# A change to a kernel

A Trainium2 kernel in raw Bass. Each change is traced through the code before it is run; then its result is given, and at the end why.

## The inputs

The reference program's inputs, by name, type and shape:

~~~text
x: float32 [16, 128, 128]
ctx_1024: float32 [16, 128, 128]
L0_xattn_Wq: float32 [16, 128, 64]
L0_xattn_Wk: float32 [16, 128, 64]
L0_xattn_Wv: float32 [16, 128, 64]
L0_xattn_Wo: float32 [1024, 128]
L0_ffn_w_gate: float32 [352, 128]
L0_ffn_w_up: float32 [352, 128]
L0_ffn_w_down: float32 [128, 352]
L1_xattn_Wq: float32 [128, 1024]
L1_xattn_Wk: float32 [128, 1024]
L1_xattn_Wv: float32 [128, 1024]
L1_xattn_Wk_ip: float32 [128, 1024]
L1_xattn_Wv_ip: float32 [128, 1024]
L1_xattn_Wo: float32 [1024, 128]
L1_xattn_bo: float32 [128]
L1_ffn_rw1: float32 [128, 512]
L1_ffn_rb1: float32 [512]
L1_ffn_rw2: float32 [512, 8]
L1_ffn_rb2: float32 [8]
L1_ffn_w1: float32 [8, 128, 512]
L1_ffn_b1: float32 [8, 512]
L1_ffn_w2: float32 [8, 512, 128]
L1_ffn_b2: float32 [8, 128]
~~~

## The kernel

This version passes the check below. Parts that the changes do not touch are left out, as marked.

~~~python
import math
from contextlib import ExitStack
import concourse.bass as bass
from concourse import mybir
ALU = mybir.AluOpType
ACT = mybir.ActivationFunctionType
AX_X = mybir.AxisListType.X
F32 = mybir.dt.float32
F32R = mybir.dt.float32r
I32 = mybir.dt.int32
U32 = mybir.dt.uint32
P = 128
B, S, D = 16, 128, 128
# ... lines 14 to 16 left out
GROUPS = B // PAIR
HB = 4
BLOCKS = H // HB
STEPS = BLOCKS * 2
# ... lines 21 to 26 left out
KT_HID = HID // P
# ... lines 28 to 38 left out
def build_program(nc, x, ctx_in, L0_Wq, L0_Wk, L0_Wv, L0_Wo, w_gate, w_up, w_down,
# ... lines 40 to 48 left out
    with keep:
        x_sb = sbuf("x_sb", [P, B, D])
        ctxT_hi = sbuf("ctxT_hi", [P, GROUPS, S, PAIR], F32R)
        ctxT_lo = sbuf("ctxT_lo", [P, GROUPS, S, PAIR], F32R)
# ... lines 53 to 158 left out
        pm_h = psum_banks(["pm_h0", "pm_h1"], mem)
        pm_y = psum_banks(["pm_y0", "pm_y1"], mem)
        pm_b, pm_l = psum_banks(["pm_b", "pm_l"], mem)
        pm_y += psum_banks(["pm_y2", "pm_y3"], mem)
        mem.close()
        s_x = [sem(f"x_loaded{q}") for q in range(QUADS)]
        s_ctx = [sem(f"ctx_loaded{q}") for q in range(QUADS)]
        s_w0 = [sem(f"w0_loaded{i}") for i in range(3)]
        s_big1 = sem("l1_raw_loaded")
        s_small = sem("small_loaded")
        s_wo0 = sem("l0_wo_loaded")
        s_const = sem("constants")
        s_split0_hi = sem("l0_hi_ready")
        s_split0_lo = sem("l0_lo_ready")
        s_ctxp = sem("ctx_transposed")
        s_ctx_hi = sem("ctx_hi_ready")
        s_ctx_lo = sem("ctx_lo_ready")
        s_split1 = sem("l1_split")
        s_fz = sem("ffn_pad_zeroed")
        s_fw = [sem(f"ffn_w_loaded{i}") for i in range(3)]
        s_bigm = sem("moe_raw_loaded")
        s_w2 = sem("w2_loaded")
        s_splitm = sem("moe_split")
        s_out = sem("out_stored")
        s_bc = [sem(f"gates_of_expert_loaded{e}") for e in range(E)]
# ... lines 184 to 191 stand in the diff
            def need(self):
                self.eng.wait_ge(self.sem, self.n)
            def link(self, ins):
                ins.then_inc(self.sem, 1)
                self.n = self.n + 1
                self.eng.wait_ge(self.sem, self.n)
        def wait_pos(eng, s, n):
            if not isinstance(n, int) or n > 0:
                eng.wait_ge(s, n)
        SS = {k: sem(k) for k in
              ("scores_ready", "masked", "shifted", "exp_ready", "sums_ready", "probs_ready", "pT_ready",
               "pT_copied", "heads_ready", "heads_copied", "out_ready", "x_updated", "q_ready", "k_ready",
               "v_ready", "q_copied", "k_copied", "v_copied", "ctx_staged", "max_ready", "sum_ready",
               "w_quant", "wT_ready", "w_hi", "w_lo", "centerA", "msA", "rstdA", "xq", "tA", "hiA", "loA", "gate",
               "tanh", "gate_read", "up", "h", "hq", "hT", "hT_copied", "down", "x_ffn", "centerC", "msC", "rstdC", "xnC",
               "tC", "hiC", "loC", "centerD", "msD", "rstdD", "xnD", "tD", "hiD", "loD")}
        NG = 2 * GROUPS
        SEGS = [[(0, S)], [(0, TEXT), (TEXT, S)]]
        def l1w(name):
            cols = slice(L1_W[name], L1_W[name] + INNER)
            return l1_hi[:, cols], l1_lo[:, cols]
        def l0w(i):
            return l0_hi[:, i, :], l0_lo[:, i, :]
# ... lines 215 to 245 stand in the diff
            nc.tensor.matmul(psum, hi[:, w_cols], act_lo, start=False, stop=False)
            return nc.tensor.matmul(psum, hi[:, w_cols], act_hi, start=False, stop=stop)
        def trunk_tensor(pe):
            def project_q(m, g, hb, lay):
                wait_pos(pe, SS["k_copied"], m)
                bank = ps_proj[(3 * hb + 1) % 2]
                for t in range(TILES):
                    cols = slice((hb * TILES + t) * P, (hb * TILES + t + 1) * P)
                    ins = three_pass(pe, bank[:, t * 256:(t + 1) * 256], WQ[lay], cols,
                                     xnT_hi[:, bass.ds(g * PAIR, PAIR), :], xnT_lo[:, bass.ds(g * PAIR, PAIR), :])
                ins.then_inc(SS["q_ready"], 1)
            def project_k(m, g, hb, lay):
                wait_pos(pe, SS["v_copied"], m - 1)
                bank = ps_proj[(3 * hb) % 2]
                for t in range(TILES):
                    cols = slice((hb * TILES + t) * P, (hb * TILES + t + 1) * P)
                    for (k0, k1), w in zip(SEGS[lay], WK[lay]):
                        ins = three_pass(pe, bank[:, t * 256 + k0 * PAIR:t * 256 + k1 * PAIR], w, cols,
                                         ctxT_hi[:, bass.ds(g, 1), k0:k1, :], ctxT_lo[:, bass.ds(g, 1), k0:k1, :])
                ins.then_inc(SS["k_ready"], 1)
            def project_v(m, G, hb, lay, last):
                if hb == 0:
                    pe.wait_ge(SS["ctx_staged"], G + 1)
                pe.wait_ge(SS["q_copied"], m + 1 + (not last))
                bank = ps_proj[(3 * hb) % 2]
                cols = slice(hb * HB * HD, (hb + 1) * HB * HD)
                for bb in range(PAIR):
                    dst = bank[:, bb * 256:(bb + 1) * 256]
                    n = 0
                    for i, (w_hi, w_lo) in enumerate(WV[lay]):
                        for st, w in ((st_lo, w_hi), (st_hi, w_lo), (st_hi, w_hi)):
                            ins = nc.tensor.matmul(dst, st[i][:, bb, :], w[:, cols], start=(n == 0),
                                                   stop=(n == 3 * len(SEGS[lay]) - 1))
                            n += 1
                ins.then_inc(SS["v_ready"], 1)
            def slot(s, n, a, c, d):
                if s == 2 and c is not None:
                    pe.wait_ge(SS["hq"], c + 1)
                    if a is not None:
                        pe.wait_ge(SS["loA"], a + 1)
                    for b in range(PAIR):
                        for t, (r0, rn) in enumerate(FT):
                            ins = nc.tensor.transpose(pf[b][0:rn, t * S:(t + 1) * S], silu_h[:, b, r0:r0 + rn],
                                                      ident[:, :])
                        ins.then_inc(SS["hT"], 1)
                if s == 0 and a is not None:
                    pe.wait_ge(SS["xq"], a + 1)
                    if isinstance(a, int) and a == 0:
# ... lines 294 to 300 stand in the diff
                if s == 3 and c is not None:
                    pe.wait_ge(SS["hT_copied"], PAIR * (c + 1))
                    for b in range(PAIR):
                        for t, (r0, rn) in enumerate(FT):
                            ins = nc.tensor.matmul(pf[1][:, b * D:(b + 1) * D], hqT[0:rn, b, t, :], dnT[0:rn, t, :],
                                                   start=(t == 0), stop=(t == len(FT) - 1))
                    ins.then_inc(SS["down"], 1)
                if s in (4, 6) and a is not None:
                    i = s // 2 - 2
                    if i == 0:
                        pe.wait_ge(SS["loA"], a + 1)
                        wait_pos(pe, SS["x_ffn"], a)
                    else:
                        pe.wait_ge(SS["gate_read"], a + 1)
                        wait_pos(pe, SS["loC"], a)
                    for b in range(PAIR):
                        dst = pf[b][:, 0:FF]
                        nc.tensor.matmul(dst, fqT_lo[:, b, :], guT_hi[:, i, :], start=True, stop=False)
                        nc.tensor.matmul(dst, fqT_hi[:, b, :], guT_lo[:, i, :], start=False, stop=False)
                        ins = nc.tensor.matmul(dst, fqT_hi[:, b, :], guT_hi[:, i, :], start=False, stop=True)
                    ins.then_inc(SS["gate"] if i == 0 else SS["up"], 1)
                if s == 5 and c is not None:
                    pe.wait_ge(SS["xnC"], c + 1)
                    if a is not None:
                        pe.wait_ge(SS["gate_read"], a + 1)
# ... lines 326 to 328 left out
                if s == 7 and d is not None:
# ... lines 330 to 332 left out
                    wait_pos(pe, SS["loD"], d)
                    for b in range(PAIR):
                        ins = nc.tensor.transpose(pf[0][:, b * S:(b + 1) * S], fz[:, b, :], ident[:, :])
                    ins.then_inc(SS["tD"], 1)
            def step(G, g, s, lay, prev, first=False, last=False, nxt=None, f=None):
                n = G * STEPS + s
                nxt = lay if nxt is None else nxt
                if s < STEPS:
                    hb, par = s // 2, s % 2
                    m = G * BLOCKS + hb
                    if par == 0:
                        pe.wait_ge(SS["q_copied"], m + 1)
                        pe.wait_ge(SS["k_copied"], m + 1)
                    if par == 0:
                        l2 = prev if s < 2 else lay
                        if l2 == 0:
                            wait_pos(pe, SS["masked"], n)
                        else:
                            wait_pos(pe, SS["shifted"], g * STEPS + s)
                        for t in range(TILES):
                            for bb in range(PAIR):
                                j = t * PAIR + bb
                                for half in range(2):
                                    rows = slice(HD * half, HD * half + HD)
                                    ins = nc.tensor.matmul(ps_scores[half][:, j * S:(j + 1) * S],
                                                           QT[hb % 2][rows, t, bb, :], KT[hb % 2][rows, t, bb, :],
# ... lines 359 to 366 stand in the diff
                    elif hb + 1 < BLOCKS:
                        project_q(m + 1, g, hb + 1, lay)
                        project_k(m + 1, g, hb + 1, lay)
                    elif not last:
                        if nxt != lay:
                            pe.wait_ge(s_split1, 2 * GROUPS)
                        if nxt == 1:
                            pe.wait_ge(SS["loC"], 1 if nxt != lay else g + 2)
                        project_q(m + 1, 0 if nxt != lay else g + 1, 0, nxt)
# ... lines 376 to 391 stand in the diff
                    pe.wait_ge(SS["pT_copied"], n - 2)
                    pe.wait_ge(SS["v_copied"], mr + 1)
                    wait_pos(pe, SS["x_updated"], mr)
                    for bb in range(PAIR):
                        for t in range(TILES):
                            for par in range(2):
                                i = t * 2 + par
                                ins = nc.tensor.matmul(
                                    ps_heads[par * HD:(par + 1) * HD, (bb * TILES + t) * S:(bb * TILES + t + 1) * S],
                                    V[hr % 2][:, bb, i * HD:(i + 1) * HD],
                                    probsT[(s - 4 + par) % 4][:, t * PAIR + bb, :], start=True, stop=True)
                    ins.then_inc(SS["heads_ready"], 1)
                if s % 2 == 1 and (s >= 5 or not first) and s < STEPS + 4:
                    mr = G * BLOCKS + (s - 5) // 2
                    hr = ((s - 5) // 2) % BLOCKS
                    lr = prev if s < 5 else lay
                    pe.wait_ge(SS["heads_copied"], mr + 1)
                    if first and s == 5:
                        pe.wait_ge(s_wo0, 16)
                    if isinstance(G, int) and G == GROUPS and s == 5:
                        pe.wait_ge(s_small, 16 * 8)
                    with_bias = hr == 0 and lr == 1
                    if with_bias:
                        nc.tensor.matmul(ps_heads[:, 0:PAIR * D], ones_row[:, :], bo2[:, :, :],
                                         start=True, stop=False, skip_group_check=True)
# ... lines 417 to 423 left out
                if last and s == 1:
# ... lines 425 to 432 left out
            trunk(pe, step)
            return slot
        def trunk_scalar(act):
# ... lines 436 to 457 left out
            def early_slot(s, n, a, c, d):
                if s == 2 and n is not None:
                    mean_square(n, 0, fx, "A")
                if s == 4 and c is not None:
                    mean_square(c, 1, fy, "C")
                if s == 6 and d is not None:
                    mean_square(d, 2, fz, "D")
            def slot(s, n, a, c, d):
                if s == 0 and a is not None:
                    act.wait_ge(SS["tA"], a + 1)
                    wait_pos(act, SS["up"], a)
                    nc.scalar.activation(fqT_hi[:, :, :].rearrange("p b s -> p (b s)"), pf[0][:, 0:PAIR * S],
                                         ACT.Copy).then_inc(SS["hiA"], 1)
                if s == 2 and c is not None:
                    for b in range(PAIR):
                        act.wait_ge(SS["hT"], PAIR * c + b + 1)
                        if b == 0:
                            wait_pos(act, SS["down"], c)
                        nc.scalar.activation(hqT[:, b, 0:2, :].rearrange("p t s -> p (t s)"),
                                             pf[b][:, 0:2 * S], ACT.Copy)
                        nc.scalar.activation(hqT[0:FT[2][1], b, 2, :], pf[b][0:FT[2][1], 2 * S:3 * S],
                                             ACT.Copy).then_inc(SS["hT_copied"], 1)
                if s == 4 and a is not None:
                    act.wait_ge(SS["gate"], a + 1)
                    wait_pos(act, SS["h"], a)
                    for b in range(PAIR):
                        ins = nc.scalar.activation(silu_h[:, b, :], pf[b][:, 0:FF], ACT.Tanh, scale=0.5)
                    ins.then_inc(SS["tanh"], 1)
                if s == 5 and c is not None:
                    high(c, pf[1], "C")
                if s == 7 and d is not None:
                    high(d, pf[0], "D")
            def step(G, g, s, lay, prev, first=False, last=False, nxt=None, f=None):
                n = G * STEPS + s
                if s < STEPS:
                    hb, par = s // 2, s % 2
# ... lines 494 to 500 stand in the diff
                    if par == 1:
                        act.wait_ge(SS["v_ready"], m + 1)
                        wait_pos(act, SS["heads_ready"], m - 1)
                        nc.scalar.activation(V[hb % 2][:, :, :].rearrange("p b d -> p (b d)"),
                                             ps_proj[(3 * hb) % 2][:, :], ACT.Copy).then_inc(SS["v_copied"], 1)
                    if lay == 0:
                        act.wait_ge(SS["max_ready"], n + 1)
                        for j in range(HB):
                            ins = nc.scalar.activation(scores[s % 4][:, j, :], scores[s % 4][:, j, :], ACT.Exp,
                                                       bias=neg_max[:, s % 4, 0, j:j + 1])
                    else:
                        act.wait_ge(SS["shifted"], g * STEPS + s + 1)
                        ins = nc.scalar.activation(scores[s % 4][:, :, :], scores[s % 4][:, :, :], ACT.Exp)
# ... lines 514 to 520 stand in the diff
                    nc.scalar.activation(probsT[(s - 2) % 4][:, :, :].rearrange("p h s -> p (h s)"),
                                         ps_pT[:, :], ACT.Copy).then_inc(SS["pT_copied"], 1)
                if s % 2 == 0 and (s >= 4 or not first) and s < STEPS + 4:
                    mr = G * BLOCKS + (s - 4) // 2
                    act.wait_ge(SS["heads_ready"], mr + 1)
                    wait_pos(act, SS["out_ready"], mr)
                    nc.scalar.activation(headsT[:, :, :, :].rearrange("p b t s -> p (b t s)"),
                                         ps_heads[:, :], ACT.Copy).then_inc(SS["heads_copied"], 1)
                if last and s == 1:
                    bias_copy(act)
                if s == STEPS - 1 and last:
                    nc.scalar.preload_act_table(ACT.Silu)
                if STEPS <= s < STEPS + KT_HID:
                    router_silu(act, 0, s - STEPS)
            nc.scalar.preload_act_table(ACT.Exp)
            copy_q(0, 0)
            copy_k(0, 0)
            trunk(act, step)
# ... lines 539 to 545 stand in the diff
                xs = x_sb[:, bass.ds(g * PAIR, PAIR), :]
                nc.vector.tensor_tensor(xs, ps_heads[:, 0:PAIR * D].rearrange("p (b d) -> p b d", b=PAIR), xs,
                                        ALU.add).then_inc(SS["x_updated"], 1)
            def over_keys(v, width):
                return v.rearrange("p (h a) -> p h a", a=1).broadcast_to([P, HB, width])
            def bc_d(v):
                return v.rearrange("p (b a) -> p b a", a=1).broadcast_to([P, PAIR, D])
            def bc_q(v):
                return v.rearrange("p (n a) -> p n a", a=1).broadcast_to([P, v.shape[-1], QB])
            def blocks(t, n):
                return t[:, 0:n].rearrange("p (n q) -> p n q", q=QB)
            def q_max(qs, src, n):
                chain.mark(nc.vector.tensor_reduce(qs[:, 2, 0:n // QB], src, AX_X, ALU.max,
                                                   apply_absolute_value=True))
            def q_inverse(qs, n):
                sc, inv, amax = (qs[:, i, 0:n // QB] for i in range(3))
                chain.need()
                chain.mark(nc.vector.tensor_scalar(sc, amax, 1.0 / 6.0, 1e-12, ALU.mult, ALU.max))
                chain.need()
                chain.mark(nc.vector.tensor_scalar(amax, sc, 1.0 + 2.0 ** -23, None, ALU.mult))
                chain.need()
                chain.mark(nc.vector.reciprocal(inv, amax))
            def q_divide(qs, dst, src):
                chain.need()
                chain.mark(nc.vector.tensor_tensor(dst, src, bc_q(qs[:, 1, 0:src.shape[1]]), ALU.mult))
            def q_exponent(xn, n):
                chain.need()
                chain.mark(nc.vector.tensor_scalar(q_c[:, 0:n].bitcast(I32), xn[:, 0:n].bitcast(I32), EXPONENT,
                                                   None, ALU.bitwise_and))
            def q_magic(n):
                chain.need()
                chain.mark(nc.vector.tensor_scalar(q_c[:, 0:n], q_c[:, 0:n], 1.0, MAGIC, ALU.max, ALU.mult))
            def q_round(xn, n):
                chain.need()
                chain.mark(nc.vector.tensor_tensor(xn[:, 0:n], xn[:, 0:n], q_c[:, 0:n], ALU.add))
            def q_back(xn, n):
                chain.need()
                chain.mark(nc.vector.tensor_tensor(xn[:, 0:n], xn[:, 0:n], q_c[:, 0:n], ALU.subtract))
            def q_scaled(qs, dst, src):
                chain.need()
                return nc.vector.tensor_tensor(dst, src, bc_q(qs[:, 0, 0:src.shape[1]]), ALU.mult)
            def quantise_weights(part):
                i, stage = divmod(part, 7)
# ... lines 589 to 610 left out
            def row_sums(which, xs):
                chain.mark(nc.vector.tensor_reduce(fmean[:, which, :], xs, AX_X, ALU.add))
            def center(which, dst, xs, name):
                chain.need()
# ... lines 615 to 631 left out
            def slot(s, part, n, a, c, d):
                at = (s, part)
                if n is not None:
                    if at == (1, 2):
                        row_sums(0, x_of(n))
                    if at == (1, 3):
# ... lines 638 to 640 left out
                    if at == (3, 0):
                        chain.mark(scale_rows(n, 0, fx, "A"))
                    if at == (3, 1):
                        chain.need()
                        q_max(q_scale[0], fxv, NX)
                    if at == (3, 2):
                        q_inverse(q_scale[0], NX)
                    if at == (3, 3):
                        q_divide(q_scale[0], fxv, fxv)
                    if at == (4, 0):
                        q_exponent(fx_flat, NX)
                    if at == (4, 2):
                        q_magic(NX)
                    if at == (4, 3):
                        q_round(fx_flat, NX)
                    if at == (5, 0):
                        q_back(fx_flat, NX)
                    if at == (5, 3):
                        q_scaled(q_scale[0], fxv, fxv).then_inc(SS["xq"], 1)
                if c is not None:
                    if at == (0, 1):
                        q_exponent(q_xn, NH)
                    if at == (0, 2):
                        q_magic(NH)
                    if at == (0, 3):
                        q_round(q_xn, NH)
                    if at == (1, 1):
                        q_back(q_xn, NH)
                    if at == (1, 2):
                        q_scaled(q_scale[1], hv, blocks(q_xn, NH)).then_inc(SS["hq"], 1)
                if a is not None and at == (0, 3):
# ... lines 672 to 675 left out
                if c is not None:
                    if at == (3, 2):
# ... lines 678 to 680 left out
                    if at == (3, 3):
                        dve.wait_ge(SS["x_ffn"], c + 1)
                    if at == (4, 0):
                        row_sums(1, x_of(c))
                        center(1, fy, x_of(c), "C")
                    if at == (4, 3):
                        scale_rows(c, 1, fy, "C").then_inc(SS["xnC"], 1)
                    if at == (5, 3):
                        low(c, pf[1], "C")
                if d is not None:
                    if at == (4, 3):
                        dve.wait_ge(SS["x_updated"], (GROUPS + d + 1) * BLOCKS)
                    if at == (5, 1):
                        row_sums(2, x_of(d))
                    if at == (5, 2):
                        center(2, fz, x_of(d), "D")
                    if at == (6, 2):
                        scale_rows(d, 2, fz, "D").then_inc(SS["xnD"], 1)
                    if at == (7, 3):
                        low(d, pf[0], "D")
                if a is not None:
                    if at == (4, 3):
# ... lines 703 to 707 left out
                    if at == (6, 3):
# ... lines 709 to 714 left out
                    if at == (6, 3):
                        dve.wait_ge(SS["h"], a + 1)
                    if at == (7, 0):
                        q_max(q_scale[1], hv, NH)
                    if at == (7, 1):
                        q_inverse(q_scale[1], NH)
                    if at == (7, 2):
# ... lines 722 to 731 left out
                for i, (k0, k1) in enumerate(SEGS[lay]):
                    ins = nc.vector.tensor_reduce(neg_max[:, s % 4, i, :], src[:, :, k0:k1], AX_X, ALU.max,
                                                  negate=True)
                ins.then_inc(SS["max_ready"], 1)
            def exp_sums(n, p4, lay):
                dve.wait_ge(SS["exp_ready"], n)
                for i, (k0, k1) in enumerate(SEGS[lay]):
                    ins = nc.vector.tensor_reduce(sums[:, p4, i, :], scores[p4][:, :, k0:k1], AX_X, ALU.add)
                ins.then_inc(SS["sum_ready"], 1)
            def invert_sums(n, p4, lay):
                dve.wait_ge(SS["sum_ready"], n)
                nc.vector.reciprocal(rsums[:, p4, 0:len(SEGS[lay]), :],
                                     sums[:, p4, 0:len(SEGS[lay]), :]).then_inc(SS["sums_ready"], 1)
            def shifted_scores(n, s):
                wait_pos(dve, SS["probs_ready"], n - 3)
                dve.wait_ge(SS["max_ready"], n + 1)
                for i, (k0, k1) in enumerate(SEGS[1]):
                    ins = nc.vector.tensor_tensor(scores[s % 4][:, :, k0:k1], bank_of(s % 2)[:, :, k0:k1],
                                                  over_keys(neg_max[:, s % 4, i, :], k1 - k0), ALU.add)
                ins.then_inc(SS["shifted"], 1)
            def step(G, g, s, lay, prev, first=False, last=False, nxt=None, f=None):
                n = G * STEPS + s
                def part(i):
                    if first and i > 0 and 2 + 3 * s + i < 21:
# ... lines 756 to 770 stand in the diff
                    exp_sums(n, p4, before)
                if s % 2 == 0 and (s >= 6 or not first) and s < STEPS + 5:
                    if s >= 6:
                        update_x(G * BLOCKS + (s - 6) // 2, g)
                    else:
                        update_x(G * BLOCKS + (s - 6) // 2, GROUPS - 1 if prev != lay else g - 1)
                if s < STEPS and s % 2 == 0:
                    if lay == 0:
                        masked_scores(n, s)
                        if has_sums:
                            invert_sums(n, p4, before)
                        masked_scores(n + 1, s + 1)
                        for par in range(2):
                            dve.wait_ge(SS["masked"], n + par + 1)
                            row_max(s + par, scores[(s + par) % 4][:, :, :], lay)
                    else:
                        dve.wait_ge(SS["scores_ready"], n + 1)
                        row_max(s, bank_of(0), lay)
                        if has_sums:
                            invert_sums(n, p4, before)
                        dve.wait_ge(SS["scores_ready"], n + 2)
                        row_max(s + 1, bank_of(1), lay)
                        for par in range(2):
                            shifted_scores(n + par, s + par)
                part(0)
                if has_sums and s % 2 == 1:
                    exp_sums(n, p4, before)
                part(1)
                if has_sums and (s % 2 == 1 or s >= STEPS):
                    invert_sums(n, p4, before)
                part(2)
                part(3)
            setup_vector(dve, quantise_weights)
            trunk(dve, step)
            for s in (5, 6):
                for i in range(4):
                    slot(s, i, None, None, None, GROUPS - 1)
            return slot
        def trunk_gpsimd(pool):
            def stage(G, g, lay):
                for i, (k0, k1) in enumerate(SEGS[lay]):
                    for st, src in ((st_hi, ctxT_hi), (st_lo, ctxT_lo)):
                        ins = nc.gpsimd.tensor_copy(st[i][:, :, k0:k1],
                                                    src[:, bass.ds(g, 1), k0:k1, :].rearrange("p g s b -> p (g b) s"))
                ins.then_inc(SS["ctx_staged"], 1)
            def rstd_of(g, which, name):
                pool.wait_ge(SS["ms" + name], g + 1)
                nc.gpsimd.tensor_tensor(frstd[:, which, :], fms[:, which, :], eps_sb[:, :],
                                        ALU.add).then_inc(SS["rstd" + name], 1)
                pool.wait_ge(SS["rstd" + name], 2 * g + 1)
                nc.gpsimd.tensor_tensor(frstd[:, which, :], frstd[:, which, :], minus_half[:, 0:PAIR],
                                        ALU.pow).then_inc(SS["rstd" + name], 1)
            def slot(s, n, a, c, d):
                if s == 2 and n is not None:
                    rstd_of(n, 0, "A")
                if s == 4 and c is not None:
                    rstd_of(c, 1, "C")
                if s == 6 and d is not None:
                    rstd_of(d, 2, "D")
# ... lines 830 to 836 stand in the diff
                    wait_pos(pool, SS["pT_ready"], n - 2)
                    for i, (k0, k1) in enumerate(SEGS[prev if s == 0 else lay]):
                        ins = nc.gpsimd.tensor_tensor(probs[(s - 1) % 2][:, :, k0:k1], scores[r][:, :, k0:k1],
                                                      rsums[:, r, i, :].rearrange("p (h a) -> p h a", a=1)
                                                      .broadcast_to([P, HB, k1 - k0]), ALU.mult)
                    ins.then_inc(SS["probs_ready"], 1)
                if lay == 0:
                    hi, lo, loaded, n_loads, split, per = l1_hi, l1_lo, s_big1, 5, s_split1, L1_COLS // GROUPS
                else:
                    hi, lo, loaded, n_loads, split, per = moe_hi, moe_lo, s_bigm, 2, s_splitm, MOE_COLS // GROUPS
                s_copy, s_low = ((1, 3), (5, 6))[lay]
                if s == s_copy:
                    if isinstance(g, int) and g == 0:
                        pool.wait_ge(loaded, 16 * n_loads)
                        if lay == 1:
                            pool.wait_ge(SS["x_updated"], GROUPS * BLOCKS)
                    cols = bass.ds(g * per, per)
                    nc.gpsimd.tensor_copy(hi[:, cols], big_raw[:, cols]).then_inc(split, 1)
                if s == s_low:
                    cols = bass.ds(g * per, per)
                    pool.wait_ge(split, 2 * g + 1)
                    nc.gpsimd.tensor_tensor(lo[:, cols], big_raw[:, cols], hi[:, cols].bitcast(F32),
                                            ALU.subtract).then_inc(split, 1)
                if s == STEPS - 1 and not last:
                    pool.wait_ge(SS["v_ready"], (G + 1) * BLOCKS)
                    if nxt != lay:
                        for st in (st_hi, st_lo):
                            nc.gpsimd.memset(st[0][:, :, TEXT:S].bitcast(F32), 0.0)
                            nc.gpsimd.memset(st[1][:, :, 0:TEXT].bitcast(F32), 0.0)
                    stage(G + 1, 0 if nxt != lay else g + 1, nxt)
            stage(0, 0, 0)
            trunk(pool, step)
            slot(6, None, None, None, GROUPS - 1)
# ... lines 870 to 876 left out
        def bias_transpose(pe):
            nb = E * KT_HID + KT_HID
            pe.wait_ge(s_small, 16 * 8)
            pe.wait_ge(SS["loC"], GROUPS)
# ... lines 881 to 885 left out
        def router_tile(pe, q, k):
            if isinstance(q, int) and q == 0:
                pe.wait_ge(s_splitm, 2 * GROUPS)
                pe.wait_ge(SS["shifted"], GROUPS * STEPS)
# ... lines 890 to 893 left out
        def router_silu(act, q, k):
            if isinstance(q, int) and q == 0:
# ... lines 896 to 900 left out
        def moe_tensor(pe, slot):
# ... lines 902 to 909 left out
            pe.wait_ge(SS["x_updated"], NG * BLOCKS)
# ... lines 911 to 913 left out
            for q in range(2, QUADS):
                if q == QUADS - 1:
                    pe.wait_ge(SS["loD"], GROUPS)
                for k in range(KT_HID):
                    router_tile(pe, q, k)
                    router_logits(q - 1, k)
                    if q == 2 and k == 0:
                        slot(7, None, None, None, GROUPS - 1)
            def first(q, e, k):
# ... lines 923 to 926 left out
            def second(q, e, k):
                pe.wait_ge(MS["e_lo"], (q * E + e) * KT_HID + k + 1)
                if isinstance(q, int) and q == 0 and k == 0:
# ... lines 930 to 958 left out
            def experts(q, is_first=False):
                for i in range(TILES_E):
                    if is_first and i < 2:
                        pe.wait_ge(MS["r_silu"], QUADS * KT_HID - 1 + i)
                    first(q, i // KT_HID, i % KT_HID)
# ... lines 964 to 977 left out
            with pe.Fori(1, QUADS) as q:
# ... lines 979 to 982 left out
        def moe_scalar(act, slot):
            for k in range(KT_HID):
                router_silu(act, 1, k)
            for q in range(2, QUADS):
                for k in range(KT_HID):
                    router_silu(act, q, k)
                    if q == 2 and k == 0:
                        slot(7, None, None, None, GROUPS - 1)
            def experts(q, first=False):
                for e in range(E):
                    for k in range(KT_HID):
                        i = (q * E + e) * KT_HID + k
                        act.wait_ge(MS["eh"], i + 1)
                        if first and e == 0:
# ... lines 997 to 1005 left out
            with act.Fori(1, QUADS) as q:
                experts(q)
        def moe_gpsimd(pool):
            pool.wait_ge(s_w2, 16)
            pool.wait_ge(SS["v_ready"], NG * BLOCKS)
# ... lines 1011 to 1017 left out
        def moe_vector(dve, slot):
            for q in range(QUADS):
# ... lines 1020 to 1024 left out
                if q == 0:
                    slot(7, 3, None, None, None, GROUPS - 1)
            chain = Chain(dve, "m_chain")
# ... lines 1028 to 1041 left out
            def gate_values():
                dve.wait_ge(MS["exp"], 1)
                chain.link(nc.vector.tensor_scalar(gate_p[:, 0, :], gate_p[:, 1, :], 1.0, None, ALU.add))
                chain.link(nc.vector.reciprocal(gate_p[:, 2, :], gate_p[:, 0, :]))
                chain.link(nc.vector.tensor_tensor(gate_p[:, 3, :], gate_p[:, 1, :], gate_p[:, 2, :], ALU.mult))
# ... lines 1047 to 1049 left out
                for c in range(TOPK):
                    chain.link(nc.vector.tensor_tensor(
                        pick[:, c, :, :], over_e(idx_f[:, :, c]),
                        iota_e[:, :].rearrange("p (a e) -> p a e", a=1).broadcast_to([P, B, E]), ALU.is_equal))
                    chain.link(nc.vector.tensor_tensor(pick[:, c, :, :], pick[:, c, :, :], over_e(gate_p[:, 2 + c, :]),
# ... lines 1055 to 1092 left out
            GATE_LAG = 4
            FIRST = {0: 15, 1: 16, 2: 17, 3: 19}
            TILES_E = E * KT_HID
            def terms(q, i, first):
                for e in range(E):
                    at = FIRST[e] if first and e in FIRST else (e + 1) * KT_HID - 1 + GATE_LAG
                    if e > 0 and i == at + 1:
                        add(q, e)
                for e in range(E):
                    at = FIRST[e] if first and e in FIRST else (e + 1) * KT_HID - 1 + GATE_LAG
                    if i == at:
                        gate(q, e)
            def experts(q, first=False):
                for i in range(TILES_E):
                    low(q, i // KT_HID, i % KT_HID)
                    if first and i == 1:
                        gate_top()
                    if first and i == 2:
                        gate_indices()
                    if first and i == 5:
                        gate_values()
                    if first and i in (9, 12, 15, 18):
                        gates_copy((i - 9) // 3)
                    if not first:
# ... lines 1117 to 1121 left out
                    terms(q, i, first)
            FINISH = 10
            experts(0, True)
            with dve.Fori(1, QUADS) as q:
# ... lines 1126 to 1244 left out
        def _(sp):
# ... lines 1246 to 1272 left out
            sp.wait_ge(s_split1, 2 * GROUPS)
# ... lines 1274 to 1276 left out
            sp.wait_ge(SS["loC"], GROUPS)
# ... lines 1278 to 1286 left out
            with sp.Fori(1, QUADS) as q:
# ... lines 1288 to 1330 left out
        def _(dve):
            dve.wait_ge(s_const, 3)
            slot = trunk_vector(dve)
            dve.wait_ge(s_small, 16 * 8)
            moe_vector(dve, slot)
# ... lines 1336 to 1355 left out
~~~

## The check

Each version is built for the chip and then run in the instruction-level simulator with its race detector on. The run must end, and the outputs must be finite and agree with the reference within bounds. A version can fail by a data race, a semaphore race, a deadlock, NaN or inf, wrong values, a read of memory that it has not written, or a refusal by the build. The simulator fills memory that was never written with NaN and refuses most reads of bytes that still belong to an earlier tile.

## Change 1, to the kernel above

~~~diff
--- before.py
+++ after.py
@@ -184,8 +184,6 @@
         class Chain:
             def __init__(self, eng, name):
                 self.eng, self.sem, self.n = eng, sem(name), 0
-            def rebase(self, n):
-                self.n = n
             def mark(self, ins):
                 ins.then_inc(self.sem, 1)
                 self.n = self.n + 1
@@ -215,31 +213,26 @@
         WQ = [l0w(0), l1w("Wq")]
         WK = [[l0w(1)], [l1w("Wk"), l1w("Wk_ip")]]
         WV = [[l0w(2)], [l1w("Wv"), l1w("Wv_ip")]]
-        def groups_of(G, g):
-            if isinstance(G, int):
-                return {k: v if 0 <= v < GROUPS else None
-                        for k, v in (("n", G - GROUPS + 3), ("a", G - GROUPS + 2), ("c", G - GROUPS + 1), ("d", G - GROUPS - 1))}
-            return {"n": g + 3, "a": g + 2, "c": g + 1, "d": g - 1}
+        FFN_FROM, FFN_TO = 2 * STEPS, (NG - 1) * STEPS - 4
+        def ffn_at(N):
+            idle = {"s": None, "n": None, "a": None, "c": None, "d": None}
+            if FFN_FROM <= N < FFN_TO:
+                u, before = (N - FFN_FROM) * 4 // 5, (N - FFN_FROM - 1) * 4 // 5
+                if u == before:
+                    return idle
+                F = u // STEPS
+                return {"s": u % STEPS, "n": F if F < GROUPS else None, "a": F - 1 if 0 <= F - 1 < GROUPS else None,
+                        "c": F - 2 if 0 <= F - 2 < GROUPS else None, "d": F - 6 if F >= 6 else None}
+            for d, at in ((4, FFN_TO), (5, FFN_TO + 4), (6, FFN_TO + 10), (7, FFN_TO + 16)):
+                if at <= N < at + 4:
+                    return {**idle, "s": 4 + N - at, "d": d}
+            return idle
         def trunk(eng, step):
-            for s in range(STEPS):
-                step(0, 0, s, 0, 0, first=True, f=groups_of(0, 0))
-            with eng.Fori(1, GROUPS - 3) as g:
-                for s in range(STEPS):
-                    step(g, g, s, 0, 0, f={"n": None, "a": None, "c": None, "d": None})
-            for G in range(GROUPS - 3, GROUPS):
-                for s in range(STEPS):
-                    step(G, G, s, 0, 0, nxt=G // (GROUPS - 1), f=groups_of(G, G))
-            for s in range(STEPS):
-                step(GROUPS, 0, s, 1, 0, f=groups_of(GROUPS, 0))
-            for s in range(STEPS):
-                step(GROUPS + 1, 1, s, 1, 1, f=groups_of(GROUPS + 1, 1))
-            with eng.Fori(2, GROUPS - 3) as g:
-                for s in range(STEPS):
-                    step(g + GROUPS, g, s, 1, 1, f=groups_of(g + GROUPS, g))
-            for G in range(NG - 3, NG):
-                for s in range(STEPS if G < NG - 1 else STEPS + 5):
-                    f = groups_of(G if s < STEPS else NG, 0)
-                    step(G, G - GROUPS, s, 1, 1, last=G == NG - 1, f=f)
+            for G in range(NG):
+                last = G == NG - 1
+                for s in range(STEPS + 5 if last else STEPS):
+                    step(G, G % GROUPS, s, G // GROUPS, 1 if G > GROUPS else 0, first=G == 0, last=last,
+                         nxt=1 if G >= GROUPS - 1 else 0, f=ffn_at(G * STEPS + s))
         def three_pass(pe, psum, w, w_cols, act_hi, act_lo, start=True, stop=True):
             hi, lo = w
             nc.tensor.matmul(psum, lo[:, w_cols], act_hi, start=start, stop=False)
@@ -294,7 +287,7 @@
                         pe.wait_ge(SS["w_lo"], 2)
                         pe.wait_ge(SS["w_hi"], 3)
                     wait_pos(pe, SS["h"], a)
-                    wait_pos(pe, SS["loD"], a - 3)
+                    wait_pos(pe, SS["loD"], a - 5)
                     for b in range(PAIR):
                         ins = nc.tensor.transpose(pf[0][:, b * S:(b + 1) * S], fx[:, b, :], ident[:, :])
                     ins.then_inc(SS["tA"], 1)
@@ -359,8 +352,8 @@
                                                            start=True, stop=True)
                                     if j == HB - 1:
                                         ins.then_inc(SS["scores_ready"], 1)
-                if s % STEPS in (1, 4):
-                    slot(s % STEPS, **f)
+                if f["s"] in (1, 4):
+                    slot(**f)
                 if s < STEPS:
                     if par == 1:
                         project_v(m, G, hb, lay, last and hb == BLOCKS - 1)
@@ -376,16 +369,16 @@
                         project_k(m + 1, 0 if nxt != lay else g + 1, 0, nxt)
                 if first:
                     weights_transpose(pe, s)
-                if s % STEPS in (0, 3, 5, 6, 7):
-                    slot(s % STEPS, **f)
+                if f["s"] in (0, 3, 5, 6, 7):
+                    slot(**f)
                 if (s >= 2 or not first) and s - 2 < STEPS:
                     pe.wait_ge(SS["probs_ready"], n - 1)
                     wait_pos(pe, SS["pT_copied"], n - 2)
                     for j in range(HB):
                         ins = nc.tensor.transpose(ps_pT[:, j * S:(j + 1) * S], probs[s % 2][:, j, :], ident[:, :])
                     ins.then_inc(SS["pT_ready"], 1)
-                if s % STEPS == 2:
-                    slot(s % STEPS, **f)
+                if f["s"] == 2:
+                    slot(**f)
                 if s % 2 == 0 and (s >= 4 or not first) and s < STEPS + 4:
                     mr = G * BLOCKS + (s - 4) // 2
                     hr = ((s - 4) // 2) % BLOCKS
@@ -494,7 +487,7 @@
                     m = G * BLOCKS + hb
                     if par == 0 and (hb + 1 < BLOCKS or not last):
                         copy_q(m + 1, (hb + 1) % BLOCKS)
-                early_slot(s % STEPS, **f)
+                early_slot(**f)
                 if s < STEPS:
                     if par == 0 and (hb + 1 < BLOCKS or not last):
                         copy_k(m + 1, (hb + 1) % BLOCKS)
@@ -514,7 +507,7 @@
                     ins.then_inc(SS["exp_ready"], 1)
                 if first:
                     weights_high(act, s)
-                slot(s % STEPS, **f)
+                slot(**f)
                 if (s >= 2 or not first) and s - 2 < STEPS:
                     act.wait_ge(SS["pT_ready"], n - 1)
                     wait_pos(act, SS["heads_ready"], G * BLOCKS + (s - 6) // 2 + 1)
@@ -539,7 +532,7 @@
             early_slot(6, None, None, None, GROUPS - 1)
             return slot
         def trunk_vector(dve):
-            chain, count = Chain(dve, "t_chain"), {}
+            chain = Chain(dve, "t_chain")
             def update_x(mr, g):
                 dve.wait_ge(SS["out_ready"], mr + 1)
                 wait_pos(dve, SS["x_updated"], mr)
@@ -756,15 +749,7 @@
                         quantise_weights(2 + 3 * s + i)
                     if first and i == 0:
                         weights_low(dve, s)
-                    slot(s % STEPS, i, **f)
-                if s == 0:
-                    if isinstance(G, int) and G == GROUPS + 1:
-                        count["before"] = chain.n
-                    if not isinstance(G, int) and lay == 1:
-                        count["first"], count["round"] = chain.n, chain.n - count["before"]
-                        chain.rebase((g - 2) * count["round"] + count["first"])
-                    if isinstance(G, int) and G == NG - 3:
-                        chain.rebase(count["first"] + (GROUPS - 5) * count["round"])
+                    slot(part=i, **f)
                 p4, before = (s - 1) % 4, prev if s == 0 else lay
                 has_sums = (s >= 1 or not first) and s - 1 < STEPS
                 if has_sums and s % 2 == 0:
@@ -830,7 +815,7 @@
             def step(G, g, s, lay, prev, first=False, last=False, nxt=None, f=None):
                 n = G * STEPS + s
                 nxt = lay if nxt is None else nxt
-                slot(s % STEPS, **f)
+                slot(**f)
                 if (s >= 1 or not first) and s - 1 < STEPS:
                     r = (s - 1) % 4
                     pool.wait_ge(SS["sums_ready"], n)
~~~

### Trace

**Step 1, hunks in order.**
- `Chain.rebase` is removed.
- `groups_of` becomes `ffn_at(N)`, with its own slot number `s`. The trunk is fully unrolled over `G` in 0..15, without `Fori`.
- PE slot 0: the `loD` threshold goes from `a - 3` to `a - 5` (guards `pf[0]`).
- PE slot calls are selected by `f["s"]`, in three positions.
- Scalar `early_slot(**f)` and `slot(**f)`.
- Vector: `count` and the rebases are removed; `slot(part=i, **f)`.
- Pool `slot(**f)`.

**Step 2, sizes.** `B` = 16 with 8 groups gives `NG` = 16. Slots 0..7 and the old `s % STEPS` selection give `STEPS` = 8 and `BLOCKS` = 4 (inferred, since the line of `H` is left out). `FFN_FROM` = 16 and `FFN_TO` = 15·8−4 = 116. The last group has 13 steps, so N ends at 132.

**Step 3, is every slot visited once?** With x = N−16, u = 4x//5.
- x = 0: u = 0, before = −1, active. x = 1: u = 0, idle. x = 2, 3, 4, 5: u = 1, 2, 3, 4. x = 6: idle.
- x = 99 gives u = 79, so F runs 0..9 with all eight slots.
- n = 0..7 at F 0..7, a = 0..7 at F 1..8, c = 0..7 at F 2..9, d = 0..3 at F 6..9.
- The tail has d = 4 at 116..119, d = 5 at 120..123, d = 6 at 126..129, and d = 7 slot 4 at 132.
- Slots 5, 6 and 7 of d = 7 are the calls after the trunk, as before. Nothing is lost or doubled, so every count is reached.

**Step 4, unrolled arguments.** G = 7: lay 0, nxt 1. G = 8: g 0, lay 1, prev 0. G = 9: prev 1. G = 15: last. All equal the former calls. `isinstance(g, int) and g == 0` was true before at G = 0 and 8, and is true now at the same two. `isinstance(a, int) and a == 0` still fires at F = 1.

**Step 5, the removed rebase.** It corrected `chain.n` for a loop traced once. Every instruction is now traced once, so `chain.n` is the true count. Whether left-out MoE lines call `rebase` is not visible; the printed uses there are `chain.link`.

**Step 6, does the FFN read x before layer 0 wrote it?** The FFN starts much earlier. Group 0's last layer-0 update is mr = 3 at G = 1, s = 4, N = 12. `row_sums(0, x_of(0))` sits at N = 18. At N = 16 `update_x` runs mr = 5 with `wait_pos(dve, SS["x_updated"], mr)`, so 5 ≥ 4 was awaited. For n = 7 the read is at N = 88, the last update at N = 68. Closed for all n.

**Step 7, does phase C overwrite xnT still needed by layer 0?** `high(c, pf[1], "C")` presumably writes the normalised input of group c. Its step is 10c+43. Layer 0 projects group c by about 8c+4. For c = 0 that is 43 against 4, for c = 7, 113 against 60. PE issues the C transposes later than those projections. The Trainium skill's TensorE page says matmuls complete in program order, so the transposes' semaphore covers the reads.

**Step 8, is C in time for layer 1?** PE waits `loC` ≥ g+2 in the even step s = 6, at N = 70+8g. The producer for c = g+1 is at 10g+53. g = −1 (the transition, N = 62): 43. g = 6: 113 against 118. The margin shrinks but stays positive. `x_ffn` of c at 10c+40 also precedes the layer-1 updates of c, which start at 8c+70: 110 against 126 for c = 7.

**Step 9, D and its own-queue wait.** DVE waits `x_updated` ≥ (8+d+1)·4 on a semaphore it raises itself, so a too-early slot would hang.
- d = 0: wait at N = 81, update at 76.
- d = 3: 111, 100. d = 4: 116, 108. d = 5: 120, 116. d = 6: 126, 124.
- d = 7: both at N = 132, value 64; `update_x` (mr = 63) stands before the parts. No hang.

**Step 10, pf[0] reuse.** At slot 0 of F, a = F−1. The last D was d = F−7 = a−6, count a−5, which equals the new threshold. F = 7: ≥ 1; F = 8: ≥ 2. At F = 9, a is None. Slot 2 then waits `hq`, which DVE emits after `low(d, pf[0], "D")` of F = 8. Tail transposes wait `loD` ≥ d.

**Step 11, back-to-back D in fz.** Could `center` for d = 5 overwrite fz before PE read d = 4? DVE's slot 7 `low` follows the D transposes through `hiD`; the helper's wait is left out, but it reads their PSUM result. `center` comes later on DVE. The d-only tail keeps this order.

**Step 12, slots at the other attention parity.** Does a cycle arise?
- The PE slot waits `xq`, `hq`, `loA`, `xnC`, `gate_read`, `loC`, `xnD` all name DVE work of an earlier active slot, so an earlier step.
- DVE parts wait for same-step PE or ACT work, such as tanh, down, hiC, hiD. PE reaches it after scores and projections, which need copies of earlier steps: `project_v` in an odd step needs `copy_q` from the even step.
- ACT before its slot needs `max_ready` n+1 or `shifted` `g * STEPS + s + 1`. DVE makes both in the even step before `part(0)`.
- Slot 4: DVE part 0 center, ACT early slot, pool rstd, DVE part 3. In an even step ACT first needs `project_q`, which PE issues after slot 4's gate; that gate waits only `loA` and `x_ffn`. No loop.
- PE's probability transposes need `probs_ready` n−1, made by pool in step n−1.

**Step 13, the tail against MoE.** `bias_transpose` at N = 121 waits `loC` ≥ 8, which points to `pf[1]`; its bank is left out. d = 6 now transposes at N = 129, beside router tiles. The existing MoE code already places slot 7 among router tiles, so `pf[0]` looks free of them. Router quad 2 needs `loD` ≥ 6; PE waits exactly that before d = 6. The last quad waits `loD` ≥ GROUPS. D results arrive later than before but are awaited. Address overlaps are left out and cannot be tested.

**Step 14, signatures.** All `slot` and `early_slot` definitions accept the keys; a None `s` matches no branch. `NG` is defined before `FFN_TO`.

**Step 15, weighing.** No printed line gives a fault. The riskiest access is the early x read by `row_sums(0, x_of(n))`, closed by `wait_pos(dve, SS["x_updated"], mr)`. The tightest schedule point is C for group 7, 113 against 118. Remaining risk lies in hidden buffer overlaps and waits. The forecast is that the version passes.

Verdict before the run: it passes the check (chance of passing: 81 in 100).

### Result

The version passed the check. It also gave the right result on a Trainium2 chip.

## Why change 1 passed

A near version failed with a data race:

~~~text
RaceCondition: Single-core race (core 0)
READ(x_sb) without proper synchronization with prior op WRITE(x_sb) which is DVE instruction #1155, but this READ is only synchronized with DVE instructions through #1154.
Prior Instruction I-11040 : DVE TensorTensor wait:S[x_updated]>=63 out=[dt.float32@x_sb_set+1792:[[2048, 128], [1, 256]]] in=[dt.float32@ps_h_set:[[512, 128], [1, 256]], dt.float32@x_sb_set+1792:[[2048, 128], [1, 256]]] op=AluOpType.add  update:S[x_updated]++1
Current Instruction I-11041 : DVE TensorReduce out=[dt.float32@fmean_set+4:[[6, 128], [1, 2]]] in=[dt.float32@x_sb_set+1792:[[2048, 128], [128, 2], [1, 128]]] op=AluOpType.add axis=AxisListType.X  update:S[t_chain]++1
~~~

From that version to this one:

~~~diff
--- before.py
+++ after.py
@@ -224,5 +224,5 @@
                 return {"s": u % STEPS, "n": F if F < GROUPS else None, "a": F - 1 if 0 <= F - 1 < GROUPS else None,
                         "c": F - 2 if 0 <= F - 2 < GROUPS else None, "d": F - 6 if F >= 6 else None}
-            for d, at in ((4, FFN_TO), (5, FFN_TO + 4), (6, FFN_TO + 10)):
+            for d, at in ((4, FFN_TO), (5, FFN_TO + 4), (6, FFN_TO + 10), (7, FFN_TO + 16)):
                 if at <= N < at + 4:
                     return {**idle, "s": 4 + N - at, "d": d}
~~~

The easiest place to break is the first DVE read of the last group's `x_sb` columns after their final layer-1 update. The final update, mr = 60 + (12−6)//2 = 63, is issued at N = 132. Right after the trunk, DVE runs slot 5 for d = 7, whose `row_sums(2, x_of(d))` reads the same columns and has no wait of its own. The only printed wait for this update on the way is in slot 4, part 3: `dve.wait_ge(SS["x_updated"], (GROUPS + d + 1) * BLOCKS)`, which is 64 for d = 7. The entry `(7, FFN_TO + 16)` gives 116 + 16 = 132, the trunk's last step, so that part runs after `update_x` and before the read.

The near version lacks the entry, so `ffn_at(132)` is idle and the wait disappears. `update_x` itself waits only for 63, which covers the updates before it. The message names this pair: I-11040 writes at offset 1792 = 7·256, I-11041 reads it, ordered only through #1154 instead of #1155. With c and a None, slot 4 for d = 7 does nothing on the other engines.

The rule is the message's, and the Trainium skill's VectorE page agrees: a DRAIN does not make a same-engine read-after-write safe. The near version on a chip: not run. The kernel before the change reached the same wait through `groups_of(NG, 0)` with `s % STEPS` = 4.

The trace in hindsight. The forecast was right. Step 3 decided it by finding "d = 7 slot 4 at 132", and step 9 recounted the threshold 64, but only as a possible hang. Neither said that this wait orders the final `x_sb` write before the post-trunk read, and step 15 named `row_sums(0, x_of(n))` as riskiest instead. One sentence of step 15 is false: C for group 7, 113 against 118, is not the tightest schedule point, because step 9 itself lists 126 against 124 for d = 6 and both at N = 132 for d = 7. The other steps hold against the printed code. Steps 7, 11, 12 and 13 leaned on left-out helpers, banks or router lines, and step 5 on unseen MoE uses of `rebase`. The simulator pass settles those doubts for the checker; the chip run gave the right result but does not prove every ordering.

To carry over. When a schedule is rewritten to place pipeline slots by step number, check that the last group still visits a slot whose only work is a wait, and that this wait falls between the last write and the first read. Program order on VectorE does not replace it.
